# A change to a kernel

A Trainium2 kernel in raw Bass. Each change is traced through the code before it is run; then its result is given, and at the end why.

## The inputs

From the reference program:

~~~python
kernel_name = 'mk_gnn_resnorm_d2_gnn_r32_842d1d'
~~~

The reference program's inputs, by name, type and shape:

~~~text
x: float32 [3125, 16]
src: int32 [103125]
dst: int32 [103125]
edge_attr_8: float32 [103125, 8]
L0_gnn_W1: float32 [8, 64]
L0_gnn_b1: float32 [64]
L0_gnn_W2: float32 [64, 256]
L0_gnn_b2: float32 [256]
L0_gnn_root: float32 [16, 16]
L0_gnn_bias: float32 [16]
L0_gnn_ln_w: float32 [16]
L0_gnn_ln_b: float32 [16]
L1_gnn_eps1: float32 []
L1_gnn_w1a: float32 [16, 16]
L1_gnn_b1a: float32 [16]
L1_gnn_w1b: float32 [16, 16]
L1_gnn_b1b: float32 [16]
L1_gnn_eps2: float32 []
L1_gnn_w2a: float32 [16, 16]
L1_gnn_b2a: float32 [16]
L1_gnn_w2b: float32 [16, 16]
L1_gnn_b2b: float32 [16]
~~~

## The kernel

This version passes the check below. Parts that the changes do not touch are left out, as marked.

~~~python
import concourse.bass as bass
from concourse import mybir
from contextlib import ExitStack
NODES, F, EDGES = 3125, 16, 103125
EDGE_F, HIDDEN = 8, 64
P = 128
H = P // F
L = -(-NODES // H)
LP = L + L % 2
TILES = 8
UNIT = 2 * TILES
UNITS = -(-EDGES // (P * UNIT))
GROUPS = 2 * UNITS
WINDOW = P // 2
DMA_CONV, DMA_GIN = 12, 6
ONEHOT = UNIT - DMA_GIN
WHOLE = L // P
REST = L - WHOLE * P
BATCH = 3
CHUNKS = [(c, min(P, L - c)) for c in range(0, L, P)]
SPLITS = 3
VECS = ["bias", "ln_w", "ln_b", "b1a", "b1b", "b2a", "eps1", "eps2"]
MATS = ["root", "w1a", "w1b", "w2a", "w2b", "mean"]
EPS = 1e-5
assert UNITS % 2 == 1 and UNITS % BATCH == 0 and SPLITS * REST <= P
def gnn_kernel(nc, x_rows, x_cols, ids, ids_all, src_rows, bases, slot_bases, edge_attr, w1, b1, w2, b2, mats, vecs,
               b2b_row, ident, iota_cols, slot_iota, columns, out):
    f32, bf16, f16, i32 = mybir.dt.float32, mybir.dt.bfloat16, mybir.dt.float16, mybir.dt.int32
    ALU, ACT, AX = mybir.AluOpType, mybir.ActivationFunctionType, mybir.AxisListType
    ctx = ExitStack()
    with ctx:
        def sb(name, shape, dt):
            return ctx.enter_context(nc.sbuf_tensor(name, shape, dt))
        def ps(name, shape, dt=f32):
            return ctx.enter_context(nc.psum_tensor(name, shape, dt))
        def sem(name):
            return ctx.enter_context(nc.semaphore(name))
        table_x1 = nc.dram_tensor("table_x1", (L * H, F), f32, kind="Internal").ap()
        l_rows = nc.dram_tensor("l_rows", (UNITS, UNIT * P), f16, kind="Internal").ap()
        table_h1 = nc.dram_tensor("table_h1", (L * H, F), f32, kind="Internal").ap()
        def scope():
            stack = ctx.enter_context(ExitStack())
            return stack, lambda name, shape, dt: stack.enter_context(nc.sbuf_tensor(name, shape, dt))
# ... lines 44 to 61 left out
        w1_sb = sb("w1_sb", [2 * EDGE_F, P], f32)
        b1_sb = sb("b1_sb", [P, 1], f32)
# ... lines 64 to 81 left out
        ids_sb = [sb(f"ids{s}", [P, 2, 2 * TILES], i32) for s in range(2)]
        ea_sb = [sb(f"ea{s}", [2 * EDGE_F, 2, P * TILES // 2], f32) for s in range(2)]
        hid_sb = [sb(f"hid{s}", [P, 2, P * TILES // 2], f32) for s in range(2)]
        rows = [sb(f"rows{s}", [P, UNIT, 2 * F], f32) for s in range(2)]
        rest1 = sb("rest1", [P, UNIT, F], f32)
# ... lines 87 to 118 left out
        h1_col = sb("h1_col", [P, L], f32)
        h1_row = sb("h1_row", [P, 4, P], f32)
        ta = sb("ta", [P, L], f32)
        tb = sb("tb", [P, L], f32)
        tc = sb("tc", [P, L], f32)
        rcnt = sb("rcnt", [H, L], f32)
        rep = sb("rep", [H, P], f32)
        y = sb("y", [P, 4 * H, F], f32)
        y2 = sb("y2", [P, 4 * H, F], f32)
        red = sb("red", [P, 4 * H], f32)
        red2 = sb("red2", [P, 4 * H], f32)
        bank = ps("bank", [P, 8, 512])
        acc, cnt, hid_ps, we_ps, node_ps = bank[:, 0, :], bank[:, 1, :], bank[:, 2, :], bank[:, 3:7, :], bank[:, 7, :]
        def local_ps(e, s):
            return bank[:, 1, P * s:P * s + P] if e.mlp else bank[:, s, 0:P]
        consts_in = sem("consts_in")
        x_in = sem("x_in")
        ids_all_in = sem("ids_all_in")
        consts_ready = sem("consts_ready")
        table_in = sem("table_in")
        v_done = sem("v_done")
        a_done = sem("a_done")
        p_done = sem("p_done")
        out_done = sem("out_done")
        zeroed = sem("zeroed")
        setup = sem("setup")
        span_sum = sem("span_sum")
        form_known = sem("form_known")
        src_l_ready = sem("src_l_ready")
        l_rows_in = sem("l_rows_in")
        slot_hots = sem("slot_hots")
        sums_done = [sem(f"sums_done{k}") for k in range(3)]
        class Local:
            def __init__(self, name, mlp, by_dma, summed):
                self.mlp, self.by_dma, self.summed = mlp, by_dma, summed
                self.onehot = UNIT - by_dma
                self.ids_in = [sem(f"{name}_ids_in{s}") for s in range(2)]
                self.l_in = [sem(f"{name}_l_in{s}") for s in range(2)]
# ... lines 157 to 160 left out
                self.gathered = [sem(f"{name}_gathered{s}") for s in range(2)]
                self.picks = [sem(f"{name}_picks{s}") for s in range(2)]
                self.chain = sem(f"{name}_chain")
                self.values = sem(f"{name}_values")
                self.part1 = sem(f"{name}_part1")
                self.rest1 = sem(f"{name}_rest1")
                self.part2 = sem(f"{name}_part2")
                self.rest2 = sem(f"{name}_rest2")
                self.part3 = sem(f"{name}_part3")
                self.dst_hots = sem(f"{name}_dst_hots")
                self.summed_unit = [sem(f"{name}_summed_unit{s}") for s in range(2)]
                self.stored = sem(f"{name}_stored")
                self.table = sem(f"{name}_table")
                self.table_steps = sem(f"{name}_table_steps")
                self.table_rest = sem(f"{name}_table_rest")
                self.slots = sem(f"{name}_slots")
                self.spreads = [sem(f"{name}_slot_spreads{j}") for j in range(BATCH)]
                self.spreads_used = [sem(f"{name}_slot_spreads_used{j}") for j in range(BATCH)]
                if mlp:
                    self.ea_in = [sem(f"{name}_ea_in{s}") for s in range(2)]
                    self.hid_made = [sem(f"{name}_hid_made{k}") for k in range(2)]
                    self.silu = [sem(f"{name}_silu{s}") for s in range(2)]
                    self.we_made = [sem(f"{name}_we_made{b}") for b in range(2)]
                    self.we_read = [sem(f"{name}_we_read{b}") for b in range(2)]
                    self.chain2 = sem(f"{name}_chain2")
                    self.reduced = sem(f"{name}_reduced")
        class Edges:
            def __init__(self, name, local):
                self.mlp, self.summed = local.mlp, local.summed
                self.ids_in, self.rows_in, self.turns, self.hots, self.vec = (
                    local.ids_in, local.rows_in, local.turns, local.src_hots, local.chain)
                self.ids_used, self.spreads = [local.part1, local.part2], [local.rest1, local.rest2]
                self.rows_used, self.scattered = local.picks, local.summed_unit
                if self.mlp:
                    self.ea_in, self.silu, self.hid_made = local.ea_in, local.silu, local.hid_made[0]
                    self.we_read = local.we_read
                    self.hid_read = sem(f"{name}_hid_read")
                    self.we_made = [[sem(f"{name}_we_made{q}{s}") for s in range(2)] for q in range(2)]
        lconv, lgin1, lgin2 = (Local(n, n == "conv", DMA_CONV if n == "conv" else DMA_GIN, d)
                               for n, d in zip(("conv", "gin1", "gin2"), sums_done))
        conv, gin1, gin2 = (Edges(f"general_{n}", l) for n, l in (("conv", lconv), ("gin1", lgin1), ("gin2", lgin2)))
        def pairs(eng, step, first=0, last=GROUPS // 2):
            with eng.Fori(first, last) as i:
                for s in range(2):
                    step(2 * i + s, i, s)
        def next_of(u, i, s):
            return u + 1, (i + 1 if s else i), 1 - s
        def second_of(u, i, s):
            return u + 2, i + 1, s
        def all_units(eng, step):
            for s in range(2):
                step(s, 0, s, 2)
            pairs(eng, lambda u, i, s: step(u, i, s, 2), first=1, last=UNITS // 2 - 1)
            for u in range(UNITS - 3, UNITS):
                step(u, u // 2, u % 2, UNITS - 1 - u)
        def in_form(eng, local, general):
            with eng.If(form[eng.engine]):
                local()
            with eng.Else():
                general()
        form = {}
        def learn_form(eng):
            eng.wait_ge(form_known, 1)
            form[eng.engine] = eng.value_load(is_local[0:1, 0:1], min_val=0, max_val=1)
        block = ctx.enter_context(nc.Block())
        @block.sync
        def _(sp):
# ... lines 228 to 230 left out
            for k in range(2):
                sp.dma_start(slot_bases_sb[WINDOW * k:WINDOW * k + WINDOW, :],
                             slot_bases[k:k + 1, :].to_broadcast([WINDOW, UNITS])).then_inc(ids_all_in, 16)
            for dst, src in ((columns_sb, columns), (slot_iota_sb, slot_iota), (iota_l, iota_cols), (w1_sb, w1), (b1_sb, b1),
                             (w2_sb, w2), (vecs_sb, vecs), (b2b_sb, b2b_row), (ident_sb, ident)):
                sp.dma_start(dst[:, :], src).then_inc(consts_in, 16)
# ... lines 237 to 246 left out
            def write_table(table, rows, width):
                for c, n in CHUNKS:
                    sp.dma_start(table.rearrange("(l h) f -> l (h f)", h=H)[c:c + n, :],
                                 rows[0:n, c // P, :]).then_inc(table_in, 16)
            def feed(e):
                def load(g, i, s, fresh=False):
                    if not fresh:
                        sp.wait_ge(e.rows_in[s], 16 * TILES * i)
                        sp.wait_ge(e.ids_used[s], i)
                    sp.dma_start(ids_sb[s][:, 0, :], ids[bass.ds(g, 1), :, :].rearrange("o p n -> p (o n)")).then_inc(e.ids_in[s], 16)
                    if e.mlp:
                        if not fresh:
                            sp.wait_ge(e.silu[s], i)
                        sp.dma_start(ea_sb[s][:, 0, :], edge_attr[bass.ds(g, 1), :, :].rearrange("o k n -> k (o n)")).then_inc(e.ea_in[s], 16)
                for g in range(2):
                    load(g, 0, g, fresh=True)
                pairs(sp, load, first=1)
            def feed_local(e):
                sp.wait_ge(e.table, 1)
                for k in range(SPLITS):
                    sp.dma_start(table_rest[REST * k:REST * k + REST, :], table[0:REST, WHOLE, k, :]).then_inc(e.table_rest, 16)
                def load(u, i, s, fresh=False):
                    if not fresh:
                        sp.wait_ge(e.rows_in[s], 16 * e.by_dma * i)
                    sp.dma_start(ids_sb[s][:, :, :], ids[bass.ds(2 * u, 2), :, :].rearrange("g p n -> p g n")).then_inc(e.ids_in[s], 16)
                    if not fresh:
                        sp.wait_ge(e.src_hots[s], i)
                    sp.dma_start(src_l_b[s][:, 0:e.onehot * P],
                                 l_rows[bass.ds(u, 1), e.by_dma * P:].to_broadcast([P, e.onehot * P])).then_inc(e.l_in[s], 16)
                    if e.mlp:
                        if not fresh:
                            sp.wait_ge(e.silu[s], 2 * i)
                        sp.dma_start(ea_sb[s][:, :, :], edge_attr[bass.ds(2 * u, 2), :, :].rearrange("g k n -> k g n")).then_inc(e.ea_in[s], 16)
                for s in range(2):
                    load(s, 0, s, fresh=True)
# ... lines 282 to 302 left out
        def _(pool):
            learn_form(pool)
            def gather(e, table):
                def step(g, i, s):
                    pool.wait_ge(e.ids_in[s], 16 * (i + 1))
                    pool.wait_ge(e.rows_used[s], i + 1)
                    pool.sem_inc(e.turns, 1)
                    for t in range(TILES):
                        pool.indirect_dma_start(
                            out=rows[s][:, t, F:2 * F], out_offset=None, in_=table,
                            in_offset=bass.IndirectOffsetOnAxis(ap=ids_sb[s][:, 0, t:t + 1], axis=0),
                        ).then_inc(e.rows_in[s], 16)
                pairs(pool, step)
            def gather_local(e, table):
                def step(u, i, s, more):
                    pool.wait_ge(e.ids_in[s], 16 * (i + 1))
                    pool.wait_ge(e.rows_used, u + 1)
                    pool.sem_inc(e.turns, 1)
                    for t in range(e.by_dma):
                        pool.indirect_dma_start(
                            out=rows[s][:, t, F:2 * F], out_offset=None, in_=table,
                            in_offset=bass.IndirectOffsetOnAxis(ap=ids_sb[s][:, t // TILES, t % TILES:t % TILES + 1], axis=0),
                        ).then_inc(e.rows_in[s], 16)
                all_units(pool, step)
            table_x = x_rows.rearrange("l (h f) -> (l h) f", f=F)
            for n, (local, general, tab) in enumerate(((lconv, conv, table_x), (lgin1, gin1, table_x1), (lgin2, gin2, table_h1))):
                if n:
                    pool.wait_ge(table_in, 16 * len(CHUNKS) * n)
                in_form(pool, lambda: gather_local(local, tab), lambda: gather(general, tab))
        @block.tensor
        def _(pe):
            for e in (lconv, lgin1, lgin2):
                for s in range(2):
                    pe.sem_inc(e.gathered[s], 1)
                    pe.sem_inc(e.summed_unit[s], 1)
                for j in range(BATCH):
                    pe.sem_inc(e.spreads_used[j], 1)
            pe.sem_inc(lconv.we_made[1], 3)
            for q in range(2):
                for s in range(2):
                    pe.sem_inc(conv.we_made[q][s], 1)
            def scatter(e, i, s):
                pe.wait_ge(e.hots[s], i + 1)
                pe.wait_ge(e.spreads[s], i + 1)
                for t in range(TILES):
                    for k in range(SPLITS):
                        mm = pe.matmul(acc[:, 0:L], spread[s][:, k, t, :, :].rearrange("p h f -> p (h f)"),
                                       hot_l[s][:, t, 0:L], start=False, stop=False, skip_group_check=True)
                    if e.mlp:
                        mm = pe.matmul(cnt[0:H, 0:L], hot_h[s][:, t, :], hot_l[s][:, t, 0:L],
                                       start=False, stop=False, skip_group_check=True)
                mm.then_inc(e.scattered[s], 1)
            def open_sums(e):
                pe.matmul(acc[:, 0:L], zero_sb[:, 0:P], zero_sb[:, :], start=True, stop=False, skip_group_check=True)
                if e.mlp:
                    pe.matmul(cnt[0:H, 0:L], zero_sb[:, 0:H], zero_sb[:, :], start=True, stop=False, skip_group_check=True)
            def close_sums(e):
                mm = pe.matmul(acc[:, 0:L], zero_sb[:, 0:P], zero_sb[:, :], start=False, stop=True, skip_group_check=True)
                if e.mlp:
                    mm = pe.matmul(cnt[0:H, 0:L], zero_sb[:, 0:H], zero_sb[:, :], start=False, stop=True, skip_group_check=True)
                mm.then_inc(e.summed, 1)
            def weights_of(hid, q):
                for half in range(2):
                    pe.matmul(we_ps[:, 2 * q + half, :], ones_sb[:, :], b2_rows[:, :, :].rearrange("p k n -> p (k n)"),
                              start=True, stop=False, skip_group_check=True)
                for k in range(2):
                    for half in range(2):
                        row = slice(64 * half, 64 * half + 64)
                        col = P * (2 * q + k)
                        mm = pe.matmul(we_ps[:, 2 * q + half, 256 * k:256 * k + 256], hid[row, col:col + P], w2_sb[row, :],
                                       start=False, stop=True, skip_group_check=True)
                return mm
            def hidden(g, i, s):
                pe.wait_ge(conv.ea_in[s], 16 * (i + 1))
                pe.wait_ge(conv.hid_read, g + 1)
                pe.matmul(hid_ps, w1_sb[:, :], ea_sb[s][:, 0, :], start=True, stop=True).then_inc(conv.hid_made, 1)
            def edge_weights(g, i, s):
                pe.wait_ge(conv.silu[s], i + 1)
                for q in range(2):
                    pe.wait_ge(conv.we_read[q], g + 1)
                    weights_of(hid_sb[s][:, 0, :], q).then_inc(conv.we_made[q][s], 1)
            pe.wait_ge(x_in, 16 * (len(CHUNKS) + 2))
            pe.wait_ge(setup, SETUP_SPAN)
            pe.matmul(node_ps[0:1, 0:1], span[:, 2:3], col_one, start=True, stop=True).then_inc(span_sum, 1)
            pe.wait_ge(consts_ready, 1)
            learn_form(pe)
            def gather_onehot(e, u, i, s):
                pe.wait_ge(e.src_hots[s], i + 1)
                pe.wait_ge(e.picks[s if not e.mlp else 0], u + 1 if e.mlp else i + 1)
                first = 0 if e.mlp else 2 + 3 * s
                for t in range(e.onehot):
                    dst = bank[:, first + t // 4, P * (t % 4):P * (t % 4) + P]
                    for c in range(WHOLE):
                        for k in range(SPLITS):
                            pe.matmul(dst, src_hot[s][:, c, P * t:P * t + P], table[:, c, k, :],
                                      start=(c == 0 and k == 0), stop=False, skip_group_check=True)
                    mm = pe.matmul(dst, src_hot[s][:, WHOLE, P * t:P * t + P], table_rest[:, :],
                                   start=False, stop=True, skip_group_check=True)
                mm.then_inc(e.gathered[s], 1)
            def sum_unit(e, u, i, s):
                pe.wait_ge(e.part3, u + 2)
                pe.wait_ge(e.dst_hots, u + 1)
                pe.wait_ge(e.stored, u + (2 if e.mlp else 1))
                n = SPLITS * F + (1 if e.mlp else 0)
                for g in range(2):
                    for t in range(TILES):
                        mm = pe.matmul(local_ps(e, s)[WINDOW * g:WINDOW * g + WINDOW, 0:n], dst_hot[s][:, :, TILES * g + t],
                                       parts[s][:, TILES * g + t, 0:n], start=(t == 0), stop=(t == TILES - 1))
                mm.then_inc(e.summed_unit[s], 1)
            def hidden_local(u, i, s):
                for k in range(2):
                    if k == 0:
                        pe.wait_ge(lconv.ea_in[s], 16 * (i + 1))
                    if not (isinstance(u, int) and u == 0):
                        pe.wait_ge(lconv.silu[1 - s], 2 * (i + s))
                    pe.matmul(bank[:, 2 + 5 * k, :], w1_sb[:, :], ea_sb[s][:, k, :], start=True, stop=True).then_inc(lconv.hid_made[k], 1)
            def edge_weights_local(u, i, s, quads):
                pe.wait_ge(lconv.silu[s], 2 * (i + 1))
                for q in quads:
                    pe.wait_ge(lconv.we_read[q % 2], 2 * u + q // 2 + 1)
                    weights_of(hid_sb[s][:, q // 2, :], q % 2).then_inc(lconv.we_made[q % 2], 1)
            def local_pass(e):
                pe.wait_ge(e.table_rest, 16 * SPLITS)
                if e.mlp:
                    hidden_local(0, 0, 0)
                gather_onehot(e, 0, 0, 0)
                def step(u, i, s, more):
                    if e.mlp:
                        edge_weights_local(u, i, s, (0, 1))
                    if more:
                        gather_onehot(e, *next_of(u, i, s))
                    if e.mlp:
                        if more:
                            hidden_local(*next_of(u, i, s))
                        edge_weights_local(u, i, s, (2, 3))
                    if not (isinstance(u, int) and u == 0):
                        sum_unit(e, u - 1, (i if s else i - 1), 1 - s)
                all_units(pe, step)
                sum_unit(e, UNITS - 1, UNITS // 2, 0)
                pe.wait_ge(e.stored, UNITS + 2)
                open_sums(e)
                with pe.Fori(0, UNITS // BATCH) as i:
                    for j in range(BATCH):
                        pe.wait_ge(e.spreads[j], i + 1)
                        cols_l = slot_l[:, bass.ds(BATCH * i + j, 1), 0:L].rearrange("p o l -> p (o l)")
                        if e.mlp:
                            pe.matmul(cnt[0:H, 0:L], slot_cnt[j][:, :], cols_l, start=False, stop=False, skip_group_check=True)
                        for k in range(SPLITS):
                            mm = pe.matmul(acc[:, 0:L], slot_spread[j][:, k, :, :].rearrange("p h f -> p (h f)"), cols_l,
                                           start=False, stop=False, skip_group_check=True)
                        mm.then_inc(e.spreads_used[j], 1)
                close_sums(e)
            def conv_step(g, i, s):
                hidden(g, i, s)
                scatter(conv, i - 1, s)
                edge_weights(g, i, s)
            def general_conv():
                open_sums(conv)
                for g in range(2):
                    hidden(g, 0, g)
                    edge_weights(g, 0, g)
                pairs(pe, conv_step, first=1)
                for s in range(2):
                    scatter(conv, GROUPS // 2 - 1, s)
                close_sums(conv)
            in_form(pe, lambda: local_pass(lconv), general_conv)
            def cols(dst, weights, src, v):
                pe.wait_ge(v_done, v)
                pe.matmul(dst, weights, src, start=True, stop=True).then_inc(p_done, 1)
            def acols(dst, weights, src, a):
                pe.wait_ge(a_done, a)
                pe.matmul(dst, weights, src, start=True, stop=True).then_inc(p_done, 1)
            def to_rows(dst, src, v):
                pe.wait_ge(v_done, v)
                for c, n in CHUNKS:
                    mm = pe.transpose(dst[0:n, c:c + P], src[:, c:c + n], ident_sb[:, :])
                mm.then_inc(p_done, 1)
            node, big = node_ps[:, 0:L], bank[:, 2, 0:L]
            cols(node, rep[:, :], rcnt[:, :], V["rcnt"])
            pe.matmul(big, mat["root"], x_col[:, :], start=True, stop=True).then_inc(p_done, 1)
            cols(node, mat["mean"], ta[:, :], V["conv_out"])
            cols(node, mat["mean"], tc[:, :], V["conv_sq"])
# ... lines 485 to 487 left out
            def gin(e):
                open_sums(e)
                pairs(pe, lambda g, i, s: scatter(e, i, s))
                close_sums(e)
# ... lines 492 to 494 left out
            to_rows(node_ps, h1_col, V["h1"])
            in_form(pe, lambda: local_pass(lgin2), lambda: gin(gin2))
            cols(node, mat["w2a"], ta[:, :], V["gin2_in"])
            pe.wait_ge(a_done, A["gin2_mid"])
            for c, n in CHUNKS:
                mm = pe.matmul(hid_ps[0:n, c:c + P], tb[:, c:c + n], mat["w2b"], start=True, stop=True)
            mm.then_inc(p_done, 1)
        @block.scalar
        def _(act):
            act.sem_inc(conv.hid_read, 1)
            for e in (lconv, lgin1, lgin2):
                act.sem_inc(e.part3, 1)
                act.sem_inc(e.stored, 2)
            act.wait_ge(consts_ready, 1)
            learn_form(act)
            def silu_local(u, i, s):
                for k in range(2):
                    act.wait_ge(lconv.hid_made[k], u + 1)
                    if k == 0:
                        act.wait_ge(lconv.we_made[1], 2 * u + 1)
                    act.activation(hid_sb[s][:, k, :], bank[:, 2 + 5 * k, :], ACT.Silu, bias=b1_sb[:, 0:1]).then_inc(lconv.silu[s], 1)
            def store(e, u, i, s):
                act.wait_ge(e.summed_unit[s], i + 2)
                n = SPLITS * F + (1 if e.mlp else 0)
                act.activation(sums[:, bass.ds(u, 1), 0:n].rearrange("p o n -> p (o n)"), local_ps(e, s)[:, 0:n], ACT.Copy).then_inc(e.stored, 1)
            def local_pass(e):
                def step(u, i, s, more):
                    if e.mlp and more:
                        silu_local(*next_of(u, i, s))
                    value = rows[s][:, :, 0:F] if e.mlp else rows[s][:, :, F:2 * F]
                    act.wait_ge(e.rows_in[s], 16 * e.by_dma * (i + 1))
                    act.wait_ge(e.values, u + 1)
                    act.wait_ge(e.summed_unit[s], i + 1)
                    act.activation(parts[s][:, :, 0:F], value, ACT.Copy).then_inc(e.part1, 1)
                    if e.mlp:
                        if not (isinstance(u, int) and u == 0):
                            act.wait_ge(slot_hots, 2 * u)
                        act.activation(slot_tmp[:, :], iota_l[:, :], ACT.Abs, bias=slot_neg[:, bass.ds(u, 1)]).then_inc(slot_hots, 1)
                    act.wait_ge(e.rest1, u + 1)
                    act.activation(parts[s][:, :, F:2 * F], rest1[:, :, :], ACT.Copy).then_inc(e.part2, 1)
                    if e.mlp:
                        act.wait_ge(slot_hots, 2 * u + 1)
                        act.activation(slot_l[:, bass.ds(u, 1), :].rearrange("p o l -> p (o l)"), slot_tmp[:, :], ACT.Relu,
                                       scale=-1.0, bias=col_one).then_inc(slot_hots, 1)
                    act.wait_ge(e.rest2, u + 1)
                    act.activation(parts[s][:, :, 2 * F:3 * F], rest2[:, :, :], ACT.Copy).then_inc(e.part3, 1)
                    if not (isinstance(u, int) and u == 0):
                        store(e, u - 1, (i if s else i - 1), 1 - s)
                if e.mlp:
                    silu_local(0, 0, 0)
                all_units(act, step)
                store(e, UNITS - 1, UNITS // 2, 0)
            def silu(g, i, s):
                act.wait_ge(conv.hid_made, g + 1)
                act.wait_ge(conv.we_made[1][s], i + 1)
                act.activation(hid_sb[s][:, 0, :], hid_ps, ACT.Silu, bias=b1_sb[:, 0:1]).then_inc(conv.silu[s], 1)
                act.wait_ge(conv.silu[s], i + 1)
                act.sem_inc(conv.hid_read, 1)
            in_form(act, lambda: local_pass(lconv), lambda: pairs(act, silu))
            def one(v, dst, src, fn, **kw):
                act.wait_ge(v_done, v)
                act.activation(dst, src, fn, **kw).then_inc(a_done, 1)
            one(V["conv_var"], tc[:, :], tb[:, :], ACT.Sqrt)
            one(V["conv_pre"], tb[:, :], ta[:, :], ACT.Silu)
            one(V["res1_var"], tc[:, :], tb[:, :], ACT.Sqrt)
            in_form(act, lambda: local_pass(lgin1), lambda: act.nop())
            act.wait_ge(p_done, PD["gin1_a"])
            act.activation(tb[:, :], node_ps[:, 0:L], ACT.Relu, bias=vec["b1a"]).then_inc(a_done, 1)
            act.wait_ge(p_done, PD["gin1_b"])
            act.activation(h1_col[:, :], hid_ps[:, 0:L], ACT.Relu, bias=vec["b1b"]).then_inc(a_done, 1)
            in_form(act, lambda: local_pass(lgin2), lambda: act.nop())
            act.wait_ge(p_done, PD["gin2_a"])
            act.activation(tb[:, :], node_ps[:, 0:L], ACT.Relu, bias=vec["b2a"]).then_inc(a_done, 1)
            one(V["shifted"], y2[:, :, :], y[:, :, :], ACT.Exp)
            one(V["expsum"], red2[:, :], red[:, :], ACT.Ln)
            one(V["out_var"], red2[:, :], red[:, :], ACT.Sqrt)
        @block.vector
        def _(dve):
            state = {"v": 0}
            def done(ins, name=None):
                state["v"] += 1
                ins.then_inc(v_done, 1)
                if name:
                    assert V[name] == state["v"], (name, state["v"])
            def after():
                dve.wait_ge(v_done, state["v"])
            for e in (lconv, lgin1, lgin2):
                dve.sem_inc(e.rows_used, 2)
                for s in range(2):
                    dve.sem_inc(e.picks[s], 1)
            for q in range(2):
                dve.sem_inc(lconv.we_read[q], 1)
            steps = {"n": 0}
            def chain(ins):
                steps["n"] += 1
                ins.then_inc(setup, 1)
            def chained():
                dve.wait_ge(setup, steps["n"])
# ... lines 593 to 640 left out
            for k in range(2):
                chained()
                ins = dve.scalar_tensor_tensor(b2_rows[:, :, :] if k else b2_left[:, 1, :, :], b2_part[:, k, :, :], keep[k],
                                               b2_left[:, 1, :, :], ALU.mult, ALU.add)
                if k == 0:
                    chain(ins)
            ins.then_inc(consts_ready, 1)
            dve.wait_ge(span_sum, 1)
            dve.tensor_scalar(is_local[:, :], node_ps[0:1, 0:1], 0.0, None, ALU.is_equal).then_inc(form_known, 1)
# ... lines 650 to 654 left out
            def build_table(e, source):
                whole = source.rearrange("p c n -> p (c n)").rearrange("p (c n) -> p c n", n=P)
                left = picked[:, 0:4, :, :].rearrange("p c h f -> p c (h f)")
                at = {"n": 0}
                def part_chain(ins):
                    at["n"] += 1
                    ins.then_inc(e.table_steps, 1)
                    dve.wait_ge(e.table_steps, at["n"])
                part_chain(dve.tensor_copy(table[:, :, 0, :], whole))
# ... lines 664 to 667 left out
            def source_hots(e, u, i, s, chunks):
                n = e.onehot * P
                for c in chunks:
                    if c == 0:
                        dve.wait_ge(e.l_in[s], 16 * (i + 1))
                        dve.wait_ge(e.gathered[s], i + 1)
                    ins = dve.tensor_scalar(src_hot[s][:, c, 0:n], src_l_b[s][:, 0:n], columns_sb[:, c:c + 1], None, ALU.is_equal)
                    if c == WHOLE:
                        ins.then_inc(e.src_hots[s], 1)
            def dest_hots(e, u, i, s):
                dve.wait_ge(e.summed_unit[s], i + 1)
                dve.tensor_tensor(dst_hot[s][:, :, :], slot_iota_sb[:, :].rearrange("p (w t) -> p w t", t=UNIT),
                                  local16[:, bass.ds(u, 1), :].to_broadcast([P, WINDOW, UNIT]), ALU.is_equal).then_inc(e.dst_hots, 1)
            def local_pass(e, source):
                build_table(e, source)
                for s in range(2):
                    source_hots(e, s, 0, s, range(WHOLE + 1))
                def step(u, i, s, more):
                    dve.wait_ge(e.gathered[s], i + 2)
                    first = 0 if e.mlp else 2 + 3 * s
                    cols_g = bank[:, first:first + 3, :].rearrange("p b n -> p (b n)")[:, 0:e.onehot * P].rearrange(
                        "p (t h f) -> p t h f", h=H, f=F)
                    mid = e.onehot // 2
                    for k, (a, b) in enumerate(((0, mid), (mid, e.onehot))):
                        mask = masks[:, bass.ds(u, 1), ONEHOT - e.onehot + a:ONEHOT - e.onehot + b, :].rearrange(
                            "p o t h -> p (o t) h").unsqueeze(3).to_broadcast([P, b - a, H, F])
                        ins = dve.tensor_tensor(picked[:, a:b, :, :], cols_g[:, a:b, :, :], mask, ALU.mult)
                        ins.then_inc(e.chain if k == 0 else e.picks[0 if e.mlp else s], 1)
                    for k, (a, b) in enumerate(((0, mid), (mid, e.onehot))):
                        if k == 0:
                            dve.wait_ge(e.chain, u + 1)
                        else:
                            dve.wait_ge(e.picks[0 if e.mlp else s], u + 2 if e.mlp else i + 2)
                        ins = dve.tensor_reduce(rows[s][:, e.by_dma + a:e.by_dma + b, F:2 * F],
                                                picked[:, a:b, :, :].rearrange("p t h f -> p t f h"), AX.X, ALU.add)
                    if not e.mlp:
                        ins.then_inc(e.values, 1)
                        dest_hots(e, u, i, s)
                    else:
                        ins.then_inc(e.chain2, 1)
                        dve.wait_ge(e.chain2, u + 1)
                        dve.wait_ge(e.rows_in[s], 16 * e.by_dma * (i + 1))
                        def product(q):
                            dve.wait_ge(e.we_made[q % 2], 2 * u + q // 2 + 1 + 3 * (q % 2))
                            if q >= 2:
                                dve.wait_ge(e.reduced, 3 * u + q - 1)
                            weights = bank[:, 3 + 2 * (q % 2):5 + 2 * (q % 2), :].rearrange("p b (k o i) -> p (b k) o i", k=2, o=F)
                            x_in_edge = rows[s][:, 4 * q:4 * q + 4, F:2 * F].unsqueeze(2).to_broadcast([P, 4, F, F])
                            dve.tensor_tensor(prod[q % 2][:, :, :, :], weights, x_in_edge, ALU.mult).then_inc(e.we_read[q % 2], 1)
                        def reduction(q):
                            dve.wait_ge(e.we_read[q % 2], 2 * u + q // 2 + 2)
                            ins = dve.tensor_reduce(rows[s][:, 4 * q:4 * q + 4, 0:F], prod[q % 2][:, :, :, :], AX.X, ALU.add)
                            ins.then_inc(e.reduced if q < 3 else e.values, 1)
                        dest_hots(e, u, i, s)
                        product(0)
                        product(1)
                        reduction(0)
                        product(2)
                        reduction(1)
                        product(3)
                        reduction(2)
                        reduction(3)
                    value = rows[s][:, :, 0:F] if e.mlp else rows[s][:, :, F:2 * F]
                    if more == 2:
                        source_hots(e, *second_of(u, i, s), (0, 1))
                    dve.wait_ge(e.part1, u + 1)
                    dve.tensor_tensor(rest1[:, :, :], value, parts[s][:, :, 0:F], ALU.subtract).then_inc(e.rest1, 1)
                    if more == 2:
                        source_hots(e, *second_of(u, i, s), (2, 3))
                    dve.wait_ge(e.part2, u + 1)
                    dve.wait_ge(e.rest1, u + 1)
                    dve.sem_inc(e.rows_used, 1)
                    dve.wait_ge(e.part3, u + 1)
                    dve.tensor_tensor(rest2[:, :, :], rest1[:, :, :], parts[s][:, :, F:2 * F], ALU.subtract).then_inc(e.rest2, 1)
                all_units(dve, step)
                dve.wait_ge(e.stored, UNITS + 2)
                at = {"n": 0}
                def chain(ins):
                    at["n"] += 1
                    ins.then_inc(e.slots, 1)
                    dve.wait_ge(e.slots, at["n"])
                chain(dve.tensor_tensor(slot_v[:, :, :], sums[:, :, 0:F], sums[:, :, F:2 * F], ALU.add))
# ... lines 750 to 766 left out
            def edge_pass(e):
                per = 9 if e.mlp else 7
                left1, left2 = rest1[:, 0:TILES, :], rest2[:, 0:TILES, :]
                def step(g, i, s):
                    at = {"n": 0}
                    def chain(ins):
                        at["n"] += 1
                        ins.then_inc(e.vec, 1)
                    def chained(back=0):
                        dve.wait_ge(e.vec, per * g + at["n"] - back)
                    dve.wait_ge(e.ids_in[s], 16 * (i + 1))
                    dve.wait_ge(e.scattered[s], i + 1)
                    dve.tensor_scalar(dst_h[:, :], ids_sb[s][:, 0, TILES:], H - 1, None, ALU.bitwise_and)
                    chain(dve.tensor_scalar(dst_l[:, :], ids_sb[s][:, 0, TILES:], 3, None, ALU.logical_shift_right))
                    chained()
                    dve.tensor_copy(dst_hf[:, :], dst_h[:, :])
                    chain(dve.tensor_copy(dst_lf[:, :], dst_l[:, :]))
                    chained()
                    dve.tensor_tensor(hot_h[s][:, :, :], dst_hf[:, :].unsqueeze(2).to_broadcast([P, TILES, H]),
                                      iota_h.unsqueeze(1).to_broadcast([P, TILES, H]), ALU.is_equal).then_inc(e.ids_used[s], 1)
                    for t in range(TILES):
                        ins = dve.tensor_scalar(hot_l[s][:, t, :], iota_l[:, :], dst_lf[:, t:t + 1], None, ALU.is_equal)
                    ins.then_inc(e.hots[s], 1)
                    dve.wait_ge(e.rows_in[s], 16 * TILES * (i + 1))
                    if e.mlp:
                        for q in range(2):
                            dve.wait_ge(e.we_made[q][s], i + 2)
                            weights = we_ps[:, 2 * q:2 * q + 2, :].rearrange("p b (k o i) -> p (b k) o i", k=2, o=F)
                            x_in_edge = rows[s][:, 4 * q:4 * q + 4, F:2 * F].unsqueeze(2).to_broadcast([P, 4, F, F])
                            dve.tensor_tensor(prod[q][:, :, :, :], weights, x_in_edge, ALU.mult).then_inc(e.we_read[q], 1)
                            dve.wait_ge(e.we_read[q], g + 2)
                            chain(dve.tensor_reduce(msg[:, 4 * q:4 * q + 4, :], prod[q][:, :, :, :], AX.X, ALU.add))
                        chained()
                        dve.sem_inc(e.rows_used[s], 1)
                        value = msg[:, :, :]
                    else:
                        value = rows[s][:, 0:TILES, F:2 * F]
                    chain(dve.tensor_copy(part[0][:, :, :], value))
                    chained()
                    chain(dve.tensor_tensor(left1, value, part[0][:, :, :], ALU.subtract))
                    chained()
                    if not e.mlp:
                        dve.sem_inc(e.rows_used[s], 1)
                    chain(dve.tensor_copy(part[1][:, :, :], left1))
                    chained()
                    chain(dve.tensor_tensor(left2, left1, part[1][:, :, :], ALU.subtract))
                    chained()
                    chain(dve.tensor_copy(part[2][:, :, :], left2))
                    chained()
                    for k in range(SPLITS):
                        ins = dve.tensor_tensor(spread[s][:, k, :, :, :],
                                                part[k][:, :, :].unsqueeze(2).to_broadcast([P, TILES, H, F]),
                                                hot_h[s][:, :, :].unsqueeze(3).to_broadcast([P, TILES, H, F]), ALU.mult)
                    ins.then_inc(e.spreads[s], 1)
                    assert at["n"] == per
                pairs(dve, step)
                dve.wait_ge(e.summed, 1)
            def normed(mean_at, sq_name, var_name, sqrt_at, out_col, last):
                dve.wait_ge(p_done, mean_at)
                done(dve.tensor_tensor(ta[:, :], ta[:, :], node_ps[:, 0:L], ALU.subtract))
                after()
                done(dve.tensor_tensor(tc[:, :], ta[:, :], ta[:, :], ALU.mult), sq_name)
                dve.wait_ge(p_done, mean_at + 1)
                done(dve.tensor_scalar(tb[:, :], node_ps[:, 0:L], EPS, None, ALU.add), var_name)
                dve.wait_ge(a_done, sqrt_at)
                done(dve.reciprocal(tb[:, :], tc[:, :]))
                after()
                done(dve.tensor_tensor(out_col, ta[:, :], tb[:, :], ALU.mult), last)
                after()
# ... lines 836 to 845 left out
            done(dve.scalar_tensor_tensor(ta[:, :], hid_ps[:, 0:L], vec["bias"], tb[:, :], ALU.add, ALU.add), "conv_out")
# ... lines 847 to 881 left out
            def per_node(col):
                return col[:, :].unsqueeze(2).to_broadcast([P, 4 * H, F])
# ... lines 884 to 908 left out
SETUP_SPAN = 8
V = {"rep": 1, "rcnt": 3, "conv_out": 6, "conv_sq": 8, "conv_var": 9, "conv_pre": 13, "res1": 14,
     "res1_sq": 16, "res1_var": 17, "x1": 19, "x1_row": 23, "gin1_in": 26, "h1": 27, "h1_row": 31, "gin2_in": 34,
     "shifted": 40, "expsum": 41, "out_var": 49, "out": 51}
A = {"conv_sqrt": 1, "conv_silu": 2, "res1_sqrt": 3, "gin1_mid": 4, "h1": 5, "gin2_mid": 6, "exp": 7, "ln": 8, "sqrt": 9}
PD = {"rep": 1, "root": 2, "x1_row": 7, "gin1_a": 8, "gin1_b": 9, "h1_row": 10, "gin2_a": 11, "logits": 12}
def kernel(**inputs):
# ... lines 916 to 940 left out
    def diagonal(w, n):
        out = np.zeros((n * w.shape[0], n * w.shape[1]), f32)
        for k in range(n):
            out[k * w.shape[0]:(k + 1) * w.shape[0], k * w.shape[1]:(k + 1) * w.shape[1]] = w
        return out
    w1 = diagonal(a["L0_gnn_W1"], 2)
    b1 = np.tile(a["L0_gnn_b1"], 2).reshape(P, 1)
# ... lines 948 to 956 left out
    arrays = {
# ... lines 958 to 960 left out
        "vecs": np.stack([np.tile(vecs[n], H) for n in VECS], axis=1),
        "b2b_row": np.broadcast_to(np.tile(a["L1_gnn_b2b"], H), (P, P)),
# ... lines 963 to 969 left out
    args = [nc.dram_tensor(f"in_{k}", v.shape, mybir.dt.from_np(v.dtype), kind="ExternalInput").ap()
            for k, v in arrays.items()]
    out = nc.dram_tensor("out_0", (NODES, F), mybir.dt.float32, kind="ExternalOutput").ap()
# ... lines 973 to 976 left out
~~~

## The check

Each version is built for the chip and then run in the instruction-level simulator with its race detector on. The run must end, and the outputs must be finite and agree with the reference within bounds. A version can fail by a data race, a semaphore race, a deadlock, NaN or inf, wrong values, a read of memory that it has not written, or a refusal by the build. The simulator fills memory that was never written with NaN and refuses most reads of bytes that still belong to an earlier tile.

## Change 1, to the kernel above

~~~diff
--- before.py
+++ after.py
@@ -131,6 +131,8 @@
         acc, cnt, hid_ps, we_ps, node_ps = bank[:, 0, :], bank[:, 1, :], bank[:, 2, :], bank[:, 3:7, :], bank[:, 7, :]
         def local_ps(e, s):
             return bank[:, 1, P * s:P * s + P] if e.mlp else bank[:, s, 0:P]
+        def gather_bank(e, s):
+            return 7 * s if e.mlp else 2 + 3 * s
         consts_in = sem("consts_in")
         x_in = sem("x_in")
         ids_all_in = sem("ids_all_in")
@@ -178,7 +180,7 @@
                 self.spreads_used = [sem(f"{name}_slot_spreads_used{j}") for j in range(BATCH)]
                 if mlp:
                     self.ea_in = [sem(f"{name}_ea_in{s}") for s in range(2)]
-                    self.hid_made = [sem(f"{name}_hid_made{k}") for k in range(2)]
+                    self.hid_made = sem(f"{name}_hid_made")
                     self.silu = [sem(f"{name}_silu{s}") for s in range(2)]
                     self.we_made = [sem(f"{name}_we_made{b}") for b in range(2)]
                     self.we_read = [sem(f"{name}_we_read{b}") for b in range(2)]
@@ -192,7 +194,7 @@
                 self.ids_used, self.spreads = [local.part1, local.part2], [local.rest1, local.rest2]
                 self.rows_used, self.scattered = local.picks, local.summed_unit
                 if self.mlp:
-                    self.ea_in, self.silu, self.hid_made = local.ea_in, local.silu, local.hid_made[0]
+                    self.ea_in, self.silu, self.hid_made = local.ea_in, local.silu, local.hid_made
                     self.we_read = local.we_read
                     self.hid_read = sem(f"{name}_hid_read")
                     self.we_made = [[sem(f"{name}_we_made{q}{s}") for s in range(2)] for q in range(2)]
@@ -388,8 +390,8 @@
             learn_form(pe)
             def gather_onehot(e, u, i, s):
                 pe.wait_ge(e.src_hots[s], i + 1)
-                pe.wait_ge(e.picks[s if not e.mlp else 0], u + 1 if e.mlp else i + 1)
-                first = 0 if e.mlp else 2 + 3 * s
+                pe.wait_ge(e.picks[s], i + 1)
+                first = gather_bank(e, s)
                 for t in range(e.onehot):
                     dst = bank[:, first + t // 4, P * (t % 4):P * (t % 4) + P]
                     for c in range(WHOLE):
@@ -409,13 +411,14 @@
                         mm = pe.matmul(local_ps(e, s)[WINDOW * g:WINDOW * g + WINDOW, 0:n], dst_hot[s][:, :, TILES * g + t],
                                        parts[s][:, TILES * g + t, 0:n], start=(t == 0), stop=(t == TILES - 1))
                 mm.then_inc(e.summed_unit[s], 1)
-            def hidden_local(u, i, s):
-                for k in range(2):
-                    if k == 0:
-                        pe.wait_ge(lconv.ea_in[s], 16 * (i + 1))
+            def hidden_local(u, i, s, k):
+                if k == 0:
+                    pe.wait_ge(lconv.ea_in[s], 16 * (i + 1))
                     if not (isinstance(u, int) and u == 0):
                         pe.wait_ge(lconv.silu[1 - s], 2 * (i + s))
-                    pe.matmul(bank[:, 2 + 5 * k, :], w1_sb[:, :], ea_sb[s][:, k, :], start=True, stop=True).then_inc(lconv.hid_made[k], 1)
+                else:
+                    pe.wait_ge(lconv.silu[s], 2 * i + 1)
+                pe.matmul(hid_ps, w1_sb[:, :], ea_sb[s][:, k, :], start=True, stop=True).then_inc(lconv.hid_made, 1)
             def edge_weights_local(u, i, s, quads):
                 pe.wait_ge(lconv.silu[s], 2 * (i + 1))
                 for q in quads:
@@ -423,20 +426,26 @@
                     weights_of(hid_sb[s][:, q // 2, :], q % 2).then_inc(lconv.we_made[q % 2], 1)
             def local_pass(e):
                 pe.wait_ge(e.table_rest, 16 * SPLITS)
+                for s in range(2):
+                    gather_onehot(e, s, 0, s)
+                    if e.mlp:
+                        for k in range(2):
+                            hidden_local(s, 0, s, k)
                 if e.mlp:
-                    hidden_local(0, 0, 0)
-                gather_onehot(e, 0, 0, 0)
+                    edge_weights_local(0, 0, 0, (0, 1))
                 def step(u, i, s, more):
                     if e.mlp:
-                        edge_weights_local(u, i, s, (0, 1))
-                    if more:
-                        gather_onehot(e, *next_of(u, i, s))
-                    if e.mlp:
+                        edge_weights_local(u, i, s, (2, 3))
                         if more:
-                            hidden_local(*next_of(u, i, s))
-                        edge_weights_local(u, i, s, (2, 3))
+                            edge_weights_local(*next_of(u, i, s), (0, 1))
+                        if more == 2:
+                            hidden_local(*second_of(u, i, s), 0)
                     if not (isinstance(u, int) and u == 0):
                         sum_unit(e, u - 1, (i if s else i - 1), 1 - s)
+                    if more == 2:
+                        gather_onehot(e, *second_of(u, i, s))
+                        if e.mlp:
+                            hidden_local(*second_of(u, i, s), 1)
                 all_units(pe, step)
                 sum_unit(e, UNITS - 1, UNITS // 2, 0)
                 pe.wait_ge(e.stored, UNITS + 2)
@@ -509,18 +518,18 @@
             learn_form(act)
             def silu_local(u, i, s):
                 for k in range(2):
-                    act.wait_ge(lconv.hid_made[k], u + 1)
+                    act.wait_ge(lconv.hid_made, 2 * u + k + 1)
                     if k == 0:
                         act.wait_ge(lconv.we_made[1], 2 * u + 1)
-                    act.activation(hid_sb[s][:, k, :], bank[:, 2 + 5 * k, :], ACT.Silu, bias=b1_sb[:, 0:1]).then_inc(lconv.silu[s], 1)
+                    act.activation(hid_sb[s][:, k, :], hid_ps, ACT.Silu, bias=b1_sb[:, 0:1]).then_inc(lconv.silu[s], 1)
             def store(e, u, i, s):
                 act.wait_ge(e.summed_unit[s], i + 2)
                 n = SPLITS * F + (1 if e.mlp else 0)
                 act.activation(sums[:, bass.ds(u, 1), 0:n].rearrange("p o n -> p (o n)"), local_ps(e, s)[:, 0:n], ACT.Copy).then_inc(e.stored, 1)
             def local_pass(e):
                 def step(u, i, s, more):
-                    if e.mlp and more:
-                        silu_local(*next_of(u, i, s))
+                    if e.mlp and more == 2:
+                        silu_local(*second_of(u, i, s))
                     value = rows[s][:, :, 0:F] if e.mlp else rows[s][:, :, F:2 * F]
                     act.wait_ge(e.rows_in[s], 16 * e.by_dma * (i + 1))
                     act.wait_ge(e.values, u + 1)
@@ -541,7 +550,8 @@
                     if not (isinstance(u, int) and u == 0):
                         store(e, u - 1, (i if s else i - 1), 1 - s)
                 if e.mlp:
-                    silu_local(0, 0, 0)
+                    for s in range(2):
+                        silu_local(s, 0, s)
                 all_units(act, step)
                 store(e, UNITS - 1, UNITS // 2, 0)
             def silu(g, i, s):
@@ -684,20 +694,20 @@
                     source_hots(e, s, 0, s, range(WHOLE + 1))
                 def step(u, i, s, more):
                     dve.wait_ge(e.gathered[s], i + 2)
-                    first = 0 if e.mlp else 2 + 3 * s
-                    cols_g = bank[:, first:first + 3, :].rearrange("p b n -> p (b n)")[:, 0:e.onehot * P].rearrange(
+                    first = gather_bank(e, s)
+                    cols_g = bank[:, first:first + -(-e.onehot // 4), :].rearrange("p b n -> p (b n)")[:, 0:e.onehot * P].rearrange(
                         "p (t h f) -> p t h f", h=H, f=F)
                     mid = e.onehot // 2
                     for k, (a, b) in enumerate(((0, mid), (mid, e.onehot))):
                         mask = masks[:, bass.ds(u, 1), ONEHOT - e.onehot + a:ONEHOT - e.onehot + b, :].rearrange(
                             "p o t h -> p (o t) h").unsqueeze(3).to_broadcast([P, b - a, H, F])
                         ins = dve.tensor_tensor(picked[:, a:b, :, :], cols_g[:, a:b, :, :], mask, ALU.mult)
-                        ins.then_inc(e.chain if k == 0 else e.picks[0 if e.mlp else s], 1)
+                        ins.then_inc(e.chain if k == 0 else e.picks[s], 1)
                     for k, (a, b) in enumerate(((0, mid), (mid, e.onehot))):
                         if k == 0:
                             dve.wait_ge(e.chain, u + 1)
                         else:
-                            dve.wait_ge(e.picks[0 if e.mlp else s], u + 2 if e.mlp else i + 2)
+                            dve.wait_ge(e.picks[s], i + 2)
                         ins = dve.tensor_reduce(rows[s][:, e.by_dma + a:e.by_dma + b, F:2 * F],
                                                 picked[:, a:b, :, :].rearrange("p t h f -> p t f h"), AX.X, ALU.add)
                     if not e.mlp:
~~~

### Trace

**Step 1. The diff, hunk by hunk.**
- `gather_bank(e, s)` is new: for conv, bank 0 (s=0) or bank 7 (s=1); for gin, banks from 2 or 5 as before.
- `hid_made` of an mlp `Local` becomes one semaphore, and `Edges` takes it without an index.
- `gather_onehot` waits on `picks[s] >= i + 1` for every pass and takes its bank from `gather_bank`.
- `hidden_local` takes `k`; both halves write `hid_ps` (bank 2) and increment the one `hid_made`.
- `local_pass` on the Tensor engine gathers two units up front, then runs two units ahead; `hidden_local(.., 1)` follows the gather.
- On Scalar, `silu_local` waits on `hid_made >= 2 * u + k + 1`, reads bank 2, and runs for `second_of` instead of `next_of`; units 0 and 1 are done up front.
- On Vector, `cols_g` spans `-(-e.onehot // 4)` banks, and `picks[s]` replaces `picks[0]`.

**Step 2. Constants and bank map.** UNITS = ceil(103125 / 2048) = 51; L = 391, WHOLE = 3, REST = 7. Conv has `onehot` = 16 - 12 = 4, so four 128-column tiles fill exactly one bank of 512 fp32. Gin has 10 tiles, 3 banks: 2–4 or 5–7. For conv the map is: 0 and 7 gather, 1 `local_ps`, 2 hidden, 3–6 edge weights. `bank[:, 7:8, :]` is in bounds and `[:, 0:512]` is its whole width. No two uses share a bank in the steady state.

**Step 3. Does bank 7 meet an earlier user?** `node_ps` is bank 7. The span matmul writes it, and Vector reads it in `is_local`, which increments `form_known`. Tensor passes `learn_form`, a wait on `form_known`, before it enters `local_pass`. The bank is free when unit 1 is gathered.

**Step 4. Picks counts.** Vector adds 1 to each `picks[s]` at the start, then 1 per unit of that parity. Gather of (i, s) needs i + 1, meaning that unit (i-1, s) has been read. Vector's own wait `i + 2` after its multiply counts 1 + (i + 1). For (0,0): gather needs 1, Vector reads at 2. For unit 50 (i=25, s=0): gather needs 26, the final value is 27. The counts agree.

**Step 5. Start of the new Tensor order in conv.** Gather 0 waits `src_hots[0] >= 1`, which Vector supplies before its unit loop. `hidden_local(0,0,0,0)` makes `hid_made` 1. Its k=1 call waits `silu[0] >= 1`; Scalar's `silu_local(0,0,0)` needs `hid_made >= 1` and `we_made[1] >= 1` (it starts at 3), so it proceeds. Then `hid_made` = 2 and `silu[0]` = 2. Unit 1 waits `silu[0] >= 2` for k=0 and `silu[1] >= 1` for k=1; `hid_made` reaches 4, and `silu[1]` reaches 2. Scalar's unit 1 needs `we_made[1] >= 3`, already held. Bank 2 is always read before it is written again. `edge_weights_local(0,0,0,(0,1))` finds `we_read` = 1 on both pairs, and `we_made` becomes 1 and 4. The start completes.

**Step 6. Edge weights in unit 0.** Tensor step 0 runs quads (2, 3) of unit 0, needing `we_read >= 2`: Vector's `product(0)` and `product(1)` give that. Then quads (0, 1) of unit 1 need `we_read >= 3`: `product(2)` and `product(3)` give it. `dest_hots(0)` needs `summed_unit[0] >= 1`, pre-incremented. Vector can finish all reductions and set `values` = 1 without a later Tensor instruction. `we_made[1]` reaches 5 with quad 3 of unit 0, and 6 with quad 1 of unit 1.

**Step 7. Does Scalar's two-unit lookahead fit the place of hidden k=1?** Scalar's step 0 has `more` = 2 and begins with `silu_local(*second_of(0, 0, 0))`, which is `silu_local(2, 1, 0)`.
- k=0 waits `hid_made >= 5` and `we_made[1] >= 5`. Tensor step 0 calls `hidden_local(2, 1, 0, 0)` after the quads; its wait `silu[1] >= 2` holds, so `hid_made` = 5. This half passes, and `silu[0]` = 3.
- k=1 waits `hid_made >= 6`. That increment comes only from `hidden_local(2, 1, 0, 1)`, which Tensor issues after `gather_onehot(e, 2, 1, 0)`.

The gather begins with `pe.wait_ge(e.src_hots[s], i + 1)`, here `src_hots[0] >= 2`. The value is 1 after Vector's initial hots. The second increment is made in Vector's step 0, by `source_hots(e, *second_of(u, i, s), (2, 3))`, where `c == WHOLE` carries it.

That call stands after `dve.wait_ge(e.part1, u + 1)`, here `part1 >= 1`. `part1` is incremented by Scalar's `act.activation(parts[s][:, :, 0:F], value, ACT.Copy).then_inc(e.part1, 1)`, which is written in the same Scalar step after `silu_local` returns both halves.

**Step 8. Can any edge of that cycle open?** Scalar waits at k=1 for Tensor's second hidden matmul; Tensor waits at the gather for Vector's chunk 3; Vector waits for `part1`; `part1` sits behind Scalar's wait. The printed pre-increments are: Tensor on `gathered`, `summed_unit`, `spreads_used`, `we_made`; Scalar on `hid_read`, `part3`, `stored`; Vector on `rows_used`, `picks`, `we_read`. None is on `part1`, `src_hots` or `hid_made`. A pre-increment of `part1` would also let Vector read `parts` before Scalar wrote it. A wait blocks its engine's own instruction stream, and the Trainium skill's big picture page gives each engine its own stream and program counter, synchronised only by semaphores, so Scalar cannot reach its copy first. Tensor's permitted pull-ahead, by the TensorE page, concerns LDWEIGHTS only, and MATMULs stay in program order. The cycle is closed on every schedule that takes the local form.

The earlier order did not have it: hidden work for u+1 followed the gather of u+1, whose hots were made one Vector step earlier, in step u-1.

**Step 9. Is the local branch taken?** `in_form` chooses it from `is_local`, computed from the input spans; the lines that form the span and the reference's `setup_inputs` are left out. 103125 = 33 × 3125 suggests 33 edges per node, about 31 nodes per group of 1024 edges if ordered by target, within the window of 64. The local form is probable, not proved. In the general form, `hidden` and `silu` use `hid_made` consistently at g + 1, so nothing there breaks.

**Step 10. The gin passes and the tail.** Gin has no hidden work, so Scalar sets `part1` freely. Gather u+2 waits for Vector's step u, and Vector's step u+1 already has its gather. `more == 2` holds through u = 48, whose second is unit 50, so units 2–50 are each gathered once. `sum_unit(u - 1)` needs `part3 >= u + 1`, available after Scalar's step u-1. No cycle appears there, but conv runs first.

**Step 11. Supplies for conv.** The load of `ea_sb[s]` waits `silu[s] >= 2 * i`, so both hidden halves have read the old slot before it is refilled. The rest of `feed_local` is partly left out and is not judged. No race was found before the stall.

**Step 12. Forecast.** The one fault found is certain in the local form: conv's first unit halts with Scalar at `hid_made >= 6`, Tensor at `src_hots[0] >= 2` and Vector at `part1 >= 1`. The remaining doubt is which form the inputs select. A deadlock is forecast.

Verdict before the run: it deadlocks (chance of passing: 5 in 100).

### Result

The version deadlocked.

~~~text
DeadlockException: Deadlock detected!
simulate(): machine quiescent with 9 timeline(s) still parked — deadlock:
  Core 0: DVE waits for ACT, ACT waits for PE, PE waits for DVE.
  The program has branches, so an instruction said to be still to come may never run.
  Core 0: DVE is stuck at I-4890 (TensorTensor, kernel.py:744): conv_part1 (Sem135) is 0 and must be >= 1. ACT I-4310 (Activation, kernel.py:537) would add 1, but comes 2 instructions after I-4306, where ACT is stuck; 7 more instructions would add to it.
  Core 0: ACT is stuck at I-4306 (Activation, kernel.py:524): conv_hid_made (Sem156) is 5 and must be >= 6. PE I-1472 (Matmult, kernel.py:421) would add 1, but comes 41 instructions after I-1430, where PE is stuck; 12 more instructions would add to it.
  Core 0: PE is stuck at I-1430 (EventSemaphore, just before kernel.py:399): conv_src_hots0 (Sem127) is 1 and must be >= 2. DVE I-4892 (TensorScalarPtr, kernel.py:684) would add 1, but comes 2 instructions after I-4890, where DVE is stuck; 3 more instructions would add to it.
  Core 0: SP is stuck at I-6407 (FusedRegOps, just before kernel.py:273): conv_rows_in0 (Sem123) is 192 and must be >= 384. PL I-514 (DMACopy, kernel.py:324) would add 16, but comes 2 instructions after I-511, where PL is stuck; 43 more instructions would add to it.
~~~

## Trying a fix

Steps 7 and 8 found this cycle: ACT holds conv_hid_made 5 against 6, PE holds conv_src_hots0 1 against 2, DVE holds conv_part1 0 against 1. The second hidden matmul has to precede the gather; it needs only the first SiLU and loaded attributes.

~~~diff
--- before.py
+++ after.py
@@ -444,7 +444,7 @@
                         sum_unit(e, u - 1, (i if s else i - 1), 1 - s)
                     if more == 2:
-                        gather_onehot(e, *second_of(u, i, s))
                         if e.mlp:
                             hidden_local(*second_of(u, i, s), 1)
+                        gather_onehot(e, *second_of(u, i, s))
                 all_units(pe, step)
                 sum_unit(e, UNITS - 1, UNITS // 2, 0)
~~~

Scalar step u can now finish both SiLU halves and add to part1, so Vector supplies the hots and Tensor gathers. sum_unit(u - 1), still ahead, needs only step u-1 of Scalar and Vector. All counts stay, and silu[s] >= 2 * i + 1 still guards hid_ps. The remaining risk is a race or stall in the conv steps or tail that the early deadlock hid, including in left-out lines; it seems small. Chance of passing: 90 in 100.

The patched version passed the check.

The run confirms the forecast: the patched version passed, and no second fault showed; it was not run on a chip. The patch cures the fault, since Scalar's second half no longer depends on the gather. It gives up the gather's place between the two hidden matmuls. Calling `source_hots(..., (2, 3))` before the `part1` wait would also open the ring by the printed code; that was not run.

## Why change 1 failed

The rule is that a wait holds back what follows on its own engine. Before the change, the hidden matmuls of unit u+1 followed a gather whose hots Vector had made in step u-1. The skill's hang page lists unsatisfiable waits as a hang, so a chip would hang too (not run).

The trace in hindsight. The forecast was right. Step 7 decided it by following the second half of unit 2 through all three engines, and step 8 checked that no printed pre-increment opens the ring. Step 9 guessed at the local form from 33 × 3125, with the span lines left out; the message settles it, since Tensor is stuck at the gather's wait and Vector at a wait on `conv_part1` that the printed code has only in the local form. Step 11 left the rest of `feed_local` unjudged; the patched version passed with those lines as they are. No second fault was named, and none showed.

To carry over. When a software pipeline is moved one unit further ahead, follow each early wait through every engine's program order, and check that no producer needs, directly or through other engines, a result that the waiting engine issues only after that wait.
